# A change to a kernel

A Trainium2 kernel in Tile for eight cores. Each change is traced through the code before it is run; then its result is given, and at the end why.

## The inputs

From the reference program:

~~~python
kernel_name = 'mk_cond_resid_d1_seqx_r2_6301cc'
_drawn_inputs = setup_float32
def setup_float32(seed: int=0):
    np.random.seed(seed)
    _w = jnp.asarray
    def _rec_inputs():
        import jax
        import jax.numpy as jnp
        _rk = jax.random.key(0)
        x = -0.0002928 + 1 * jax.random.normal(jax.random.fold_in(_rk, 1), (8, 512, 512), jnp.float32)
        _lenS = 512 - jax.random.randint(jax.random.fold_in(_rk, 7), (8,), 0, max(1, 512 // 4) + 1, jnp.int32)
        _lenS2 = 512 - jax.random.randint(jax.random.fold_in(_rk, 8), (8,), 0, max(1, 512 // 4) + 1, jnp.int32)
        cond_1024 = 0.0061147 + 1.02565 * jax.random.normal(jax.random.fold_in(_rk, 11), (8, 512), jnp.float32)
        return (x, cond_1024)
    x, cond_1024 = _rec_inputs()
    def _L0_cond_setup():
        import jax, jax.numpy as jnp
        import numpy as np
        D_MODEL = 512
        NUM_HEADS = 16
        HEAD_DIM = D_MODEL // NUM_HEADS
        def _split_heads(t):
            B, S, _ = t.shape
            return t.reshape(B, S, NUM_HEADS, HEAD_DIM).transpose(0, 2, 1, 3)
        key = jax.random.key(0)
        ks = jax.random.split(key, 8)
        B, S = (4, 512)
        scale = 1.0 / np.sqrt(D_MODEL)
        return {'x': jax.random.normal(ks[0], (B, S, D_MODEL), jnp.float32), 'tokens': jax.random.normal(ks[1], (B, 1, D_MODEL), jnp.float32), 'Wq': jax.random.normal(ks[2], (D_MODEL, D_MODEL), jnp.float32) * scale, 'bq': jnp.zeros((D_MODEL,), jnp.float32), 'Wk': jax.random.normal(ks[3], (D_MODEL, D_MODEL), jnp.float32) * scale, 'bk': jnp.zeros((D_MODEL,), jnp.float32), 'Wv': jax.random.normal(ks[4], (D_MODEL, D_MODEL), jnp.float32) * scale, 'bv': jnp.zeros((D_MODEL,), jnp.float32)}
    _L0_cond_all = _L0_cond_setup()
    _L0_cond_in = {k: v for k, v in _L0_cond_all.items() if k in ('Wq', 'bq', 'Wk', 'bk', 'Wv', 'bv')}
    del _L0_cond_all
    return {'x': x, 'cond_1024': cond_1024, 'L0_cond_Wq': _L0_cond_in['Wq'], 'L0_cond_bq': _L0_cond_in['bq'], 'L0_cond_Wk': _L0_cond_in['Wk'], 'L0_cond_bk': _L0_cond_in['bk'], 'L0_cond_Wv': _L0_cond_in['Wv'], 'L0_cond_bv': _L0_cond_in['bv']}
def setup_float32(seed=0):
    import zlib
    import numpy as np
    out = dict(_drawn_inputs(seed))
    spreads = {'L0_cond_bq': (0.0, 0.38), 'L0_cond_bk': (0.0, 0.8), 'L0_cond_bv': (0.0, 0.1)}
    factors = {}
    for name, (base, spread) in spreads.items():
        noise = np.random.default_rng([zlib.crc32(name.encode()), seed]).standard_normal(out[name].shape)
        drawn = base * np.exp(spread * noise) if base else spread * noise
        out[name] = jnp.asarray(drawn.astype(out[name].dtype))
    for name, factor in factors.items():
        out[name] = (out[name] * factor).astype(out[name].dtype)
    return out
def setup_inputs():
    return {k: jnp.asarray(v).astype(jnp.bfloat16) for k, v in setup_float32(0).items()}
~~~

## The kernel

This version passes the check below.

~~~python
import math
import concourse.bass as bass
from concourse import mybir
from concourse.libnrt import (
    PhysicalAddress,
    get_dma_mask_from_physical,
    logical_to_physical_core_id,
)
from concourse.masks import make_identity
BF = mybir.dt.bfloat16
F32 = mybir.dt.float32
ACT = mybir.ActivationFunctionType
ALU = mybir.AluOpType
ENG = mybir.EngineType
R = 8
S = 512
D = 512
H = 16
HD = 32
P = 128
NT = S // P
NG = 4
ARMS = 128
HP = P // 2
NREC = (NG * NT + 1) * 4
SUM_MIN, SUM_MAX = 1e-25, 1e25
C2 = 2 * P
def input_shard_spec():
    return {}
def _peer(arm, rank):
    lg = arm.logical - arm.logical % 8 + rank
    phys = logical_to_physical_core_id(lg, node_id_4=arm.node_id_4, trn_type="TRN2")
    return PhysicalAddress.from_phys(phys, node_id=arm.node_id_4)
def _mask(arm, src, dst):
    return get_dma_mask_from_physical(_peer(arm, src).phys, _peer(arm, dst).phys)
def kernel(tc, ins, outs):
    nc = tc.nc
    x, cond = ins["x"], ins["cond_1024"]
    wq, wk, wv = ins["L0_cond_Wq"], ins["L0_cond_Wk"], ins["L0_cond_Wv"]
    bq, bv = ins["L0_cond_bq"], ins["L0_cond_bv"]
    ov = outs[0][:, :, :].rearrange("r (t p) d -> p t r d", p=P)
    scale = 1.0 / math.sqrt(HD)
    with (
        tc.sbuf_pool(name="const", bufs=1) as const,
        tc.sbuf_pool(name="work", bufs=3) as work,
        tc.sbuf_pool(name="probs", bufs=20) as probs,
        tc.psum_pool(name="ps_s", bufs=3) as ps_s,
        tc.psum_pool(name="ps_m", bufs=2) as ps_m,
    ):
        recv_a = [const.tile([P, R, 2, C2], BF, name=f"recv_a{k}") for k in range(2)]
        recv_b = [const.tile([P if k < NT - 1 else HP, R, C2], BF, name=f"recv_b{k}") for k in range(NT + 1)]
        xT = const.tile([P, NT, S], BF, name="xT")
        w0T = [const.tile([P, NT, P], BF, name=f"w0T{k}") for k in range(2)]
        wqT = const.tile([P, NT, D - P], BF, name="wqT")
        wkT = const.tile([P, NT, D - P], BF, name="wkT")
        wvT = const.tile([P, NT, D], BF, name="wvT")
        w0 = const.tile([P, 2, D], BF, name="w0")
        xs = const.tile([P, NT, D], BF, name="xs")
        bvb = const.tile([P, D], BF, name="bvb")
        xb = const.tile([P, NT, D], F32, name="xb")
        xs2 = const.tile([HP, C2], BF, name="xs2")
        xb2 = const.tile([HP, C2], F32, name="xb2")
        tT = const.tile([P, NT], BF, name="tT")
        bqT = const.tile([P, NT], BF, name="bqT")
        vsb = [const.tile([P, NT, H // 2, HD + 1], BF, name=f"vsb{c}") for c in range(2)]
        ident = const.tile([P, P], BF, name="ident")
        junk = const.tile([P, S], BF, name="junk")
        dummy = const.tile([P, 1], F32, name="dummy")
        recs = const.tile([P, NREC], F32, name="recs")
        in_range = const.tile([P, NREC], F32, name="in_range")
        flags = const.tile([P, R], F32, name="flags")
        xn = const.tile([P, NT, D], BF, name="xn")
        q_all = const.tile([P, NG, S], BF, name="q_all")
        k_all = const.tile([P, NG, S], BF, name="k_all")
        v_all = const.tile([P, NT, H, HD + 1], BF, name="v_all")
        ones = const.tile([P, 1], F32, name="ones")
        unsafe = const.tile([1, 1], mybir.dt.int32, name="unsafe")
        def piece_a(q):
            return recv_a[q // 2][:, 0, q % 2]
        h = S // 2
        nc.vector.memset(dummy[:], 0.0)
        with tc.manual_schedule(engines={ENG.SP, ENG.Pool, ENG.Activation}):
            nc.sync.dma_start(w0[:, 1], wk[0:P, :])
            nc.scalar.dma_start(w0[:, 0], wq[0:P, :])
            make_identity(nc, ident[:])
            for arm in tc.SwitchCoreId([ENG.SP, ENG.Pool], n=ARMS):
                me = arm.logical % R
                nc.sync.dma_start_transpose(xT[:, :, 0:h], x[me, 0:h])
                nc.sync.dma_start_transpose(xT[:, :, h:], x[me, h:])
                nc.gpsimd.dma_start(
                    tT[:], cond[me].rearrange("(t p) -> p t", p=P), allow_slow_non_contiguous=True
                )
            nc.scalar.activation(dummy[:], dummy[:], ACT.Exp)
            nc.scalar.dma_start(bqT[:], bq[:].rearrange("(t p) -> p t", p=P), allow_slow_non_contiguous=True)
            nc.sync.dma_start_transpose(wkT[:], wk[P:D, :])
            nc.sync.dma_start_transpose(wqT[:], wq[P:D, :])
            nc.sync.dma_start_transpose(wvT[:], wv[:, :])
            for arm in tc.SwitchCoreId([ENG.SP], n=ARMS):
                me = arm.logical % R
                nc.sync.dma_start(xs[:], x[me].rearrange("(t p) d -> p t d", p=P))
                nc.sync.dma_start(xs2[:], x[me, S - HP :, C2:])
            nc.sync.dma_start(bvb[:], bv[:].partition_broadcast(P))
        nc.vector.memset(junk[:], 0.0)
        nc.gpsimd.memset(recs[HP:, NREC - 8 :], 1.0)
        nc.gpsimd.memset(flags[:], float(NREC))
        nc.gpsimd.memset(ones[:], 1.0)
        for c in range(2):
            nc.gpsimd.memset(vsb[c][:, :, :, HD : HD + 1], 1.0)
        for t in range(NT):
            nc.gpsimd.tensor_tensor(xb[:, t], xs[:, t], bvb[:], op=ALU.add)
        nc.gpsimd.tensor_tensor(xb2[:], xs2[:], bvb[0:HP, C2:], op=ALU.add)
        qT = [const.tile([P, S], BF, name=f"qT{g}") for g in range(NG)]
        kT = [const.tile([P, S], BF, name=f"kT{g}") for g in range(NG)]
        pts = {}
        def w_cols(n, g):
            if g == 0:
                return w0T[n]
            return (wqT, wkT)[n][:, :, (g - 1) * P : g * P]
        def proj(n, g, lo=0, hi=S, ps=None):
            w = w_cols(n, g)
            ps = ps_m.tile([P, hi - lo], F32, name="ps", tag="m") if ps is None else ps
            for kt in range(NT):
                nc.tensor.matmul(ps[:], w[:, kt], xT[:, kt, lo:hi], start=kt == 0, stop=kt == NT - 1)
            if n == 0:
                for a, b in ((lo, lo + P), (lo + P, hi)):
                    if a < b:
                        nc.vector.tensor_scalar(
                            qT[g][:, a:b], ps[:, a - lo : b - lo], qb[:, g : g + 1], None, op0=ALU.add
                        )
            elif g == 0:
                nc.scalar.copy(kT[g][:, lo:hi], ps[:])
            else:
                nc.vector.tensor_copy(kT[g][:, lo:hi], ps[:])
        def bias_q(g0, g1, pb=None):
            if pb is None:
                pb = ps_m.tile([P, NG], F32, name="pb", tag="m")
            for g in range(g0, g1):
                w = w_cols(0, g)
                for kt in range(NT):
                    nc.tensor.matmul(pb[:, g : g + 1], w[:, kt], tT[:, kt : kt + 1], start=kt == 0, stop=kt == NT - 1)
            nc.vector.scalar_tensor_tensor(
                qb[:, g0:g1], bqT[:, g0:g1], 2.0, pb[:, g0:g1], op0=ALU.mult, op1=ALU.add
            )
        def proj_v(t0, c):
            cs = slice(c * C2, (c + 1) * C2)
            pv = ps_m.tile([P, 2, C2], F32, name="pv", tag="m")
            for t in range(2):
                ts = slice((t0 + t) * P, (t0 + t + 1) * P)
                for kt in range(NT):
                    nc.tensor.matmul(
                        pv[:, t], xT[:, kt, ts], wvT[:, kt, cs], start=kt == 0, stop=kt == NT - 1, skip_group_check=True
                    )
            nc.vector.tensor_copy(
                vsb[c][:, t0 : t0 + 2, :, 0:HD], pv[:].rearrange("p t (h d) -> p t h d", d=HD)
            )
        def scores(i):
            g, q = divmod(i, NT)
            s = [ps_s.tile([P, 2, NT, P], F32, name="s") for _ in range(2)]
            pts[i] = [probs.tile([P, 2, NT, P], BF, name="pt") for _ in range(2)]
            for kt in range(NT):
                for hh in range(4):
                    r = slice(hh * HD, (hh + 1) * HD)
                    nc.tensor.matmul(
                        s[hh // 2][:, hh % 2, kt],
                        kT[g][r, kt * P : (kt + 1) * P],
                        qT[g][r, q * P : (q + 1) * P],
                        start=True,
                        stop=True,
                        skip_group_check=True,
                    )
            for qs in [slice(0, P)] if i < NG * NT - 1 else [slice(0, HP), slice(HP, P)]:
                for j in range(2):
                    nc.scalar.activation(pts[i][j][:, :, :, qs], s[j][:, :, :, qs], ACT.Exp, scale=scale)
        def weigh(*units):
            n = P if units[0][1] is None else HP
            if units[0][0] == 3 * NT - 1:
                acc = ps_s.tile([P, 1, 4, HD + 1], F32, name="acc", tag="s")
            else:
                acc = ps_m.tile([n, len(units), 4, HD + 1], F32, name="acc", tag="m")
            for u, (i, k) in enumerate(units):
                lo = (k or 0) * HP
                for hh in range(4):
                    for kt in range(NT):
                        nc.tensor.matmul(
                            acc[:, u, hh],
                            pts[i][hh // 2][:, hh % 2, kt, lo : lo + n],
                            vsb[i // NT // 2][:, kt, 4 * (i // NT % 2) + hh],
                            start=kt == 0,
                            stop=kt == NT - 1,
                            skip_group_check=True,
                        )
            c0 = 4 * (units[0][0] + (units[0][1] or 0))
            rec = recs[0:n, c0 : c0 + 4 * len(units)].rearrange("p (u h o) -> p u h o", h=4, o=1)
            nc.vector.reciprocal(rec, acc[:, :, :, HD : HD + 1])
            tmp = work.tile([n, len(units), 4, HD], F32, name="tmp")
            nc.vector.tensor_tensor(
                tmp[:], acc[:, :, :, 0:HD], rec.broadcast_to([n, len(units), 4, HD]), op=ALU.mult
            )
            for u, (i, k) in enumerate(units):
                g, q = divmod(i, NT)
                cs = slice((g % 2) * P, (g % 2 + 1) * P)
                add = nc.vector if i >= 3 * NT else nc.gpsimd
                if g < 2:
                    parts = [(slice(0, n), piece_a(q), xb[:, q])]
                elif q < NT - 1:
                    parts = [(slice(0, n), recv_b[q][:, 0], xb[:, q])]
                elif k is None:
                    parts = [
                        (slice(j * HP, (j + 1) * HP), recv_b[q + j][:, 0], xb[j * HP : (j + 1) * HP, q]) for j in range(2)
                    ]
                else:
                    parts = [(slice(0, n), recv_b[q + k][:, 0], xb2[:] if k else xb[0:HP, q])]
                for rows, dst, res in parts:
                    if res.shape[1] == D:
                        res = res[:, g * P : (g + 1) * P]
                    else:
                        res = res[:, cs]
                    add.tensor_tensor(dst[:, cs], tmp[rows, u].rearrange("p h d -> p (h d)"), res, op=ALU.add)
        qb = const.tile([P, NG], F32, name="qb")
        with tc.collective(replica_groups=[list(range(R))], shared_outs=[t[:] for t in recv_a + recv_b + [flags]], sems=10) as cc:
            done = cc.sems[8]
            def exchange(*pieces):
                for arm in tc.SwitchCoreId([ENG.Pool, ENG.SP], n=ARMS):
                    me = arm.logical % R
                    if me == 0 and pieces[0][0] == 0:
                        cc.wait_entry_barrier(synchronizes=[t[:] for t in recv_a + recv_b + [flags]])
                    for slot, buf, stores in pieces:
                        if me:
                            to = _peer(arm, 0)
                            cc.remote_dma(
                                buf(me),
                                buf(0),
                                remote_sem=cc.sems[slot],
                                local_sem=done,
                                pid=to.pnc,
                                routing_id=to.rid,
                                dma_engine_mask=_mask(arm, me, 0),
                            )
                        else:
                            n = sum(bin(_mask(arm, r, 0)).count("1") for r in range(1, R))
                            cc.wait_inc(cc.sems[slot], n, acquire=[src for _, src in stores])
                            for dst, src in stores:
                                if dst is None:
                                    continue
                                nc.sync.dma_start(dst, src)
            def send_a(k):
                exchange(
                    (
                        k,
                        lambda r: recv_a[k][:, r].rearrange("p t c -> p (t c)"),
                        [(ov[:, 2 * k + t, :, 0:C2], recv_a[k][:, :, t]) for t in range(2)],
                    )
                )
            def send_b(q):
                exchange((2 + q, lambda r: recv_b[q][:, r], [(ov[:, q, :, C2:D], recv_b[q][:])]))
            def send_b2():
                def half(j):
                    rows = slice(j * HP, (j + 1) * HP)
                    return 4 + j, lambda r: recv_b[2][rows, r], [(ov[rows, 2, :, C2:D], recv_b[2][rows])]
                exchange(half(0), half(1))
            def send_b3(j):
                b = recv_b[3 + j]
                exchange((6 + j, lambda r: b[:, r], [(ov[j * HP : (j + 1) * HP, 3, :, C2:D], b[:])]))
            with tc.manual_schedule(engines={ENG.PE, ENG.Activation, ENG.DVE}):
                def spin(n):
                    warm = ps_m.tile([P, h], F32, name="warm", tag="m")
                    for _ in range(n):
                        nc.tensor.matmul(warm[:], junk[:, 0:P], junk[:, 0:h], start=True, stop=True)
                spin(10)
                for n in (1, 0):
                    tp = ps_s.tile([P, 2, NT, P], BF, name="s")
                    for kt in range(NT):
                        nc.tensor.transpose(tp[:, 0, kt], w0[:, n, kt * P : (kt + 1) * P], ident[:])
                    nc.vector.tensor_copy(w0T[n][:], tp[:, 0])
                first = ps_s.tile([P, 2, NT, P], F32, name="s")
                for _ in range(2):
                    nc.tensor.matmul(
                        first[:, 1].rearrange("p t c -> p (t c)")[:, 0:h], junk[:, 0:P], junk[:, 0:h], start=True, stop=True
                    )
                proj(1, 0, 0, h)
                bias_q(0, 1, first[:, 0, 0])
                proj(0, 0, 0, P)
                proj(1, 0, h, S, first[:, 1].rearrange("p t c -> p (t c)")[:, 0:h])
                scores(0)
                proj(0, 0, P, S)
                plan = {
                    0: [(proj, 1, 1)],
                    1: [(bias_q, 1, NG), (proj, 0, 1)],
                    2: [(proj_v, 0, 0)],
                    3: [(proj_v, 2, 0)],
                    4: [(proj, 1, 2)],
                    5: [(proj, 0, 2)],
                    6: [(weigh, (0, None), (1, None)), (weigh, (2, None), (3, None))],
                    7: [(weigh, (4, None), (5, None)), (send_a, 0)],
                    8: [(proj, 1, 3), (weigh, (6, None), (7, None)), (send_a, 1)],
                    9: [(proj, 0, 3)],
                    10: [(proj_v, 0, 1)],
                    11: [(proj_v, 2, 1)],
                    12: [(weigh, (8, None))],
                    13: [(weigh, (9, None))],
                    14: [(weigh, (10, None)), (weigh, (14, None)), (send_b2,), (weigh, (11, None)), (spin, 2)],
                    15: [(weigh, (15, 0)), (send_b3, 0), (weigh, (15, 1)), (send_b3, 1)],
                }
                early = {13: [(weigh, (12, None)), (send_b, 0)], 14: [(weigh, (13, None)), (send_b, 1)]}
                for w in range(NG * NT):
                    for f, *a in early.get(w, []):
                        f(*a)
                    if w + 1 < NG * NT:
                        scores(w + 1)
                    for f, *a in plan[w]:
                        f(*a)
            nc.vector.tensor_scalar(in_range[:], recs[:], 1.0 / SUM_MAX, 1.0 / SUM_MIN, op0=ALU.max, op1=ALU.min)
            nc.vector.scalar_tensor_tensor(
                in_range[:], in_range[:], 1.0, recs[:], op0=ALU.mult, op1=ALU.is_equal, accum_out=flags[:, 0:1]
            )
            exchange((9, lambda r: flags[:, r : r + 1], [(None, flags[:])]))
            for arm in tc.SwitchCoreId([ENG.Pool], n=ARMS):
                me = arm.logical % R
                if me:
                    cc.wait_inc(
                        done,
                        9 * bin(_mask(arm, me, 0)).count("1"),
                        acquire_for_writing=[t[:, 0] for t in recv_a + recv_b],
                        block_collective=True,
                    )
        total = ps_m.tile([1, R], F32, name="total", tag="m")
        nc.tensor.matmul(total[:], ones[:], flags[:], start=True, stop=True)
        count = work.tile([1, 1], F32, name="count")
        nc.vector.tensor_reduce(count[:], total[:], axis=mybir.AxisListType.X, op=ALU.add)
        nc.vector.tensor_scalar(unsafe[:], count[:], float(R * P * NREC), None, op0=ALU.not_equal)
        redo = nc.values_load(unsafe[0:1, 0:1], min_val=0, max_val=1)
        with tc.If(redo > 0):
            nc.gpsimd.memset(v_all[:, :, :, HD : HD + 1], 1.0)
            with tc.For_i(0, R, 1) as b:
                nc.gpsimd.dma_start(xn[:], x[bass.ds(b, 1)].rearrange("o (t p) d -> p (o t) d", p=P))
                nc.gpsimd.dma_start(
                    tT[:], cond[bass.ds(b, 1)].rearrange("o (t p) -> p (o t)", p=P), allow_slow_non_contiguous=True
                )
                with tc.For_i(0, NT, 1) as t:
                    ts = bass.ds(t * P, P)
                    xt = ps_m.tile([P, NT, P], BF, name="xt", tag="m")
                    for kt in range(NT):
                        nc.tensor.transpose(xt[:, kt], xn[:, bass.ds(t, 1), kt * P : (kt + 1) * P], ident[:])
                    nc.vector.tensor_copy(xT[:, :, ts], xt[:])
                    va = ps_m.tile([P, D], F32, name="va", tag="m")
                    for kt in range(NT):
                        nc.tensor.matmul(va[:], xT[:, kt, ts], wvT[:, kt], start=kt == 0, stop=kt == NT - 1)
                    nc.vector.tensor_copy(
                        v_all[:, bass.ds(t, 1), :, 0:HD], va[:].rearrange("p (o h d) -> p o h d", o=1, d=HD)
                    )
                bias_q(0, NG, ps_m.tile([P, NG], F32, name="pb", tag="m"))
                for g in range(NG):
                    for n in range(2):
                        ps = ps_m.tile([P, S], F32, name="ps", tag="m")
                        for kt in range(NT):
                            nc.tensor.matmul(ps[:], w_cols(n, g)[:, kt], xT[:, kt], start=kt == 0, stop=kt == NT - 1)
                        if n == 0:
                            nc.vector.tensor_scalar(q_all[:, g], ps[:], qb[:, g : g + 1], None, op0=ALU.add)
                        else:
                            nc.vector.tensor_copy(k_all[:, g], ps[:])
                with tc.For_i(0, NT, 1) as q, tc.For_i(0, NG, 1) as g:
                    row = work.tile([P, P], BF, name="row")
                    res = work.tile([P, P], F32, name="res")
                    gs, g1, q1 = bass.ds(g * P, P), bass.ds(g, 1), bass.ds(q, 1)
                    nc.vector.tensor_tensor(res[:], xn[:, q1, gs], bvb[:, gs], op=ALU.add)
                    for hh in range(4):
                        r = slice(hh * HD, (hh + 1) * HD)
                        sc = ps_s.tile([P, S], F32, name="sc", tag="s")
                        qh = work.tile([HD, P], BF, name="qh")
                        kh = work.tile([HD, S], BF, name="kh")
                        nc.vector.tensor_copy(qh[:], q_all[r, g1, bass.ds(q * P, P)].rearrange("p o c -> p (o c)"))
                        nc.gpsimd.tensor_copy(kh[:], k_all[r, g1, :].rearrange("p o c -> p (o c)"))
                        nc.tensor.matmul(sc[:], qh[:], kh[:], start=True, stop=True)
                        peak = work.tile([P, 1], F32, name="peak")
                        nc.vector.tensor_reduce(peak[:], sc[:], axis=mybir.AxisListType.X, op=ALU.max)
                        nc.vector.tensor_scalar(peak[:], peak[:], -scale, None, op0=ALU.mult)
                        pr = work.tile([P, S], BF, name="pr")
                        nc.scalar.activation(pr[:], sc[:], ACT.Exp, bias=peak[:], scale=scale)
                        prt = ps_m.tile([P, NT, P], BF, name="prt", tag="m")
                        for kt in range(NT):
                            nc.tensor.transpose(prt[:, kt], pr[:, kt * P : (kt + 1) * P], ident[:])
                        prs = work.tile([P, NT, P], BF, name="prs")
                        nc.vector.tensor_copy(prs[:], prt[:])
                        av = ps_m.tile([P, HD + 1], F32, name="av", tag="m")
                        for kt in range(NT):
                            nc.tensor.matmul(
                                av[:], prs[:, kt], v_all[:, kt, bass.ds(g * 4 + hh, 1)], start=kt == 0, stop=kt == NT - 1
                            )
                        inv = work.tile([P, 1], F32, name="inv")
                        nc.vector.reciprocal(inv[:], av[:, HD : HD + 1])
                        nc.vector.scalar_tensor_tensor(
                            row[:, r], av[:, 0:HD], inv[:], res[:, r], op0=ALU.mult, op1=ALU.add
                        )
                    nc.gpsimd.dma_start(
                        outs[0][bass.ds(b, 1), bass.ds(q * P, P), gs].rearrange("o p d -> p (o d)"), row[:]
                    )
~~~

## The check

Each version is built for the chip and then run in the instruction-level simulator with its race detector on. The run must end, and the outputs must be finite and agree with the reference within bounds. A version can fail by a data race, a semaphore race, a deadlock, NaN or inf, wrong values, a read of memory that it has not written, or a refusal by the build. The simulator fills memory that was never written with NaN and refuses most reads of bytes that still belong to an earlier tile. Tile gives a tile its slot at its first write; tiles of one tag take their slots in the order in which the code first writes them, while other ready work may be reordered; a deadlock over slots is found when the kernel is built.

## Change 1, to the kernel above

~~~diff
--- before.py
+++ after.py
@@ -22,8 +22,10 @@
 NG = 4
 ARMS = 128
 HP = P // 2
+HS = S // 2
+XW = S + 8
 NREC = (NG * NT + 1) * 4
-SUM_MIN, SUM_MAX = 1e-25, 1e25
+SUM_MIN, SUM_MAX = 1e-30, 1e30
 C2 = 2 * P
 def input_shard_spec():
     return {}
@@ -43,13 +45,13 @@
     with (
         tc.sbuf_pool(name="const", bufs=1) as const,
         tc.sbuf_pool(name="work", bufs=3) as work,
-        tc.sbuf_pool(name="probs", bufs=20) as probs,
-        tc.psum_pool(name="ps_s", bufs=3) as ps_s,
+        tc.sbuf_pool(name="probs", bufs=1) as probs,
+        tc.psum_pool(name="ps_s", bufs=2) as ps_s,
         tc.psum_pool(name="ps_m", bufs=2) as ps_m,
     ):
         recv_a = [const.tile([P, R, 2, C2], BF, name=f"recv_a{k}") for k in range(2)]
         recv_b = [const.tile([P if k < NT - 1 else HP, R, C2], BF, name=f"recv_b{k}") for k in range(NT + 1)]
-        xT = const.tile([P, NT, S], BF, name="xT")
+        xT = const.tile([P, NT, XW], BF, name="xT")
         w0T = [const.tile([P, NT, P], BF, name=f"w0T{k}") for k in range(2)]
         wqT = const.tile([P, NT, D - P], BF, name="wqT")
         wkT = const.tile([P, NT, D - P], BF, name="wkT")
@@ -60,7 +62,6 @@
         xb = const.tile([P, NT, D], F32, name="xb")
         xs2 = const.tile([HP, C2], BF, name="xs2")
         xb2 = const.tile([HP, C2], F32, name="xb2")
-        tT = const.tile([P, NT], BF, name="tT")
         bqT = const.tile([P, NT], BF, name="bqT")
         vsb = [const.tile([P, NT, H // 2, HD + 1], BF, name=f"vsb{c}") for c in range(2)]
         ident = const.tile([P, P], BF, name="ident")
@@ -77,7 +78,6 @@
         unsafe = const.tile([1, 1], mybir.dt.int32, name="unsafe")
         def piece_a(q):
             return recv_a[q // 2][:, 0, q % 2]
-        h = S // 2
         nc.vector.memset(dummy[:], 0.0)
         with tc.manual_schedule(engines={ENG.SP, ENG.Pool, ENG.Activation}):
             nc.sync.dma_start(w0[:, 1], wk[0:P, :])
@@ -85,10 +85,10 @@
             make_identity(nc, ident[:])
             for arm in tc.SwitchCoreId([ENG.SP, ENG.Pool], n=ARMS):
                 me = arm.logical % R
-                nc.sync.dma_start_transpose(xT[:, :, 0:h], x[me, 0:h])
-                nc.sync.dma_start_transpose(xT[:, :, h:], x[me, h:])
+                nc.sync.dma_start_transpose(xT[:, :, HS:S], x[me, 0:HS])
+                nc.sync.dma_start_transpose(xT[:, :, 0:HS], x[me, HS:])
                 nc.gpsimd.dma_start(
-                    tT[:], cond[me].rearrange("(t p) -> p t", p=P), allow_slow_non_contiguous=True
+                    xT[:, :, S], cond[me].rearrange("(t p) -> p t", p=P), allow_slow_non_contiguous=True
                 )
             nc.scalar.activation(dummy[:], dummy[:], ACT.Exp)
             nc.scalar.dma_start(bqT[:], bq[:].rearrange("(t p) -> p t", p=P), allow_slow_non_contiguous=True)
@@ -111,79 +111,94 @@
         nc.gpsimd.tensor_tensor(xb2[:], xs2[:], bvb[0:HP, C2:], op=ALU.add)
         qT = [const.tile([P, S], BF, name=f"qT{g}") for g in range(NG)]
         kT = [const.tile([P, S], BF, name=f"kT{g}") for g in range(NG)]
-        pts = {}
+        where = {}
         def w_cols(n, g):
             if g == 0:
                 return w0T[n]
             return (wqT, wkT)[n][:, :, (g - 1) * P : g * P]
-        def proj(n, g, lo=0, hi=S, ps=None):
+        def proj(n, g, half):
             w = w_cols(n, g)
-            ps = ps_m.tile([P, hi - lo], F32, name="ps", tag="m") if ps is None else ps
+            c0, c1 = (0, HS) if half else (HS, S + (n == 0))
+            ps = ps_m.tile([P, HS + 1], F32, name="ps", tag="m")
             for kt in range(NT):
-                nc.tensor.matmul(ps[:], w[:, kt], xT[:, kt, lo:hi], start=kt == 0, stop=kt == NT - 1)
+                nc.tensor.matmul(ps[:, 0 : c1 - c0], w[:, kt], xT[:, kt, c0:c1], start=kt == 0, stop=kt == NT - 1)
+            ts = slice(half * HS, (half + 1) * HS)
             if n == 0:
-                for a, b in ((lo, lo + P), (lo + P, hi)):
-                    if a < b:
-                        nc.vector.tensor_scalar(
-                            qT[g][:, a:b], ps[:, a - lo : b - lo], qb[:, g : g + 1], None, op0=ALU.add
-                        )
-            elif g == 0:
-                nc.scalar.copy(kT[g][:, lo:hi], ps[:])
+                if not half:
+                    nc.vector.scalar_tensor_tensor(
+                        qb[:, g : g + 1], bqT[:, g : g + 1], 2.0, ps[:, HS : HS + 1], op0=ALU.mult, op1=ALU.add
+                    )
+                nc.vector.tensor_scalar(qT[g][:, ts], ps[:, 0:HS], qb[:, g : g + 1], None, op0=ALU.add)
+            elif g == 0 and not half:
+                nc.scalar.copy(kT[g][:, ts], ps[:, 0:HS])
             else:
-                nc.vector.tensor_copy(kT[g][:, lo:hi], ps[:])
-        def bias_q(g0, g1, pb=None):
-            if pb is None:
-                pb = ps_m.tile([P, NG], F32, name="pb", tag="m")
-            for g in range(g0, g1):
-                w = w_cols(0, g)
-                for kt in range(NT):
-                    nc.tensor.matmul(pb[:, g : g + 1], w[:, kt], tT[:, kt : kt + 1], start=kt == 0, stop=kt == NT - 1)
-            nc.vector.scalar_tensor_tensor(
-                qb[:, g0:g1], bqT[:, g0:g1], 2.0, pb[:, g0:g1], op0=ALU.mult, op1=ALU.add
-            )
-        def proj_v(t0, c):
-            cs = slice(c * C2, (c + 1) * C2)
-            pv = ps_m.tile([P, 2, C2], F32, name="pv", tag="m")
-            for t in range(2):
-                ts = slice((t0 + t) * P, (t0 + t + 1) * P)
-                for kt in range(NT):
+                nc.vector.tensor_copy(kT[g][:, ts], ps[:, 0:HS])
+        def proj_v(t, c):
+            c0 = (t * P + HS) % S
+            pv = ps_m.tile([P, C2], F32, name="pv", tag="m")
+            for kt in range(NT):
+                nc.tensor.matmul(
+                    pv[:], xT[:, kt, c0 : c0 + P], wvT[:, kt, c * C2 : (c + 1) * C2], start=kt == 0, stop=kt == NT - 1
+                )
+            nc.vector.tensor_copy(vsb[c][:, t, :, 0:HD], pv[:].rearrange("p (h d) -> p h d", d=HD))
+        def block(g, kts, qts):
+            return [(4 * g + hh, kts, qts) for hh in range(4)]
+        lo2, hi2, all4 = (0, 1), (2, 3), (0, 1, 2, 3)
+        banks = [b for kts, qts in ((lo2, lo2), (lo2, hi2), (hi2, lo2), (hi2, hi2)) for b in block(0, kts, qts)]
+        for g, qts in ((1, lo2), (1, hi2), (2, lo2), (3, lo2), (2, hi2)):
+            banks += block(g, lo2, qts) + block(g, hi2, qts)
+        banks += block(3, all4, (2,)) + block(3, all4, (3,))
+        tiles = [banks[0:2], banks[2:4], banks[4:6]]
+        tiles += [banks[b : b + 3] for b in range(6, len(banks) - 4, 3)]
+        tiles += [banks[-4:-1], banks[-1:]]
+        sc_of, pt_of = {}, {}
+        def scores(i):
+            tile = tiles[i]
+            if i == len(tiles) - 1:
+                sc = ps_m.tile([P, 1, S], F32, name="sl", tag="m")
+            else:
+                sc = ps_s.tile([P, 3, S], F32, name="s")
+            sc_of[i] = sc
+            pt_of[i] = probs.tile([P, len(tile), S], BF, name=f"pt{i}")
+            for m in range(len(tile[0][1])):
+                for b, (hd, kts, qts) in enumerate(tile):
+                    if m >= len(kts):
+                        continue
+                    r = slice(hd % 4 * HD, (hd % 4 + 1) * HD)
+                    n = len(qts) * P
                     nc.tensor.matmul(
-                        pv[:, t], xT[:, kt, ts], wvT[:, kt, cs], start=kt == 0, stop=kt == NT - 1, skip_group_check=True
-                    )
-            nc.vector.tensor_copy(
-                vsb[c][:, t0 : t0 + 2, :, 0:HD], pv[:].rearrange("p t (h d) -> p t h d", d=HD)
-            )
-        def scores(i):
-            g, q = divmod(i, NT)
-            s = [ps_s.tile([P, 2, NT, P], F32, name="s") for _ in range(2)]
-            pts[i] = [probs.tile([P, 2, NT, P], BF, name="pt") for _ in range(2)]
-            for kt in range(NT):
-                for hh in range(4):
-                    r = slice(hh * HD, (hh + 1) * HD)
-                    nc.tensor.matmul(
-                        s[hh // 2][:, hh % 2, kt],
-                        kT[g][r, kt * P : (kt + 1) * P],
-                        qT[g][r, q * P : (q + 1) * P],
+                        sc[:, b, m * n : (m + 1) * n],
+                        kT[hd // 4][r, kts[m] * P : (kts[m] + 1) * P],
+                        qT[hd // 4][r, qts[0] * P : (qts[0] + len(qts)) * P],
                         start=True,
                         stop=True,
                         skip_group_check=True,
                     )
-            for qs in [slice(0, P)] if i < NG * NT - 1 else [slice(0, HP), slice(HP, P)]:
-                for j in range(2):
-                    nc.scalar.activation(pts[i][j][:, :, :, qs], s[j][:, :, :, qs], ACT.Exp, scale=scale)
+                    for j, q in enumerate(qts):
+                        where[hd, kts[m], q] = (i, b, m * n + j * P)
+        def exps(i, rows=slice(0, P)):
+            n = len(tiles[i])
+            if rows == slice(0, P):
+                nc.scalar.activation(pt_of[i][:], sc_of[i][:, 0:n], ACT.Exp, scale=scale)
+            else:
+                dst, src = (
+                    a.rearrange("p b (k q) -> p (b k) q", q=P)[:, :, rows] for a in (pt_of[i][:], sc_of[i][:, 0:n])
+                )
+                nc.scalar.activation(dst, src, ACT.Exp, scale=scale)
         def weigh(*units):
             n = P if units[0][1] is None else HP
-            if units[0][0] == 3 * NT - 1:
-                acc = ps_s.tile([P, 1, 4, HD + 1], F32, name="acc", tag="s")
+            if units[0] in ((NG * NT - 2, None), (NG * NT - 1, 1)):
+                acc = ps_s.tile([n, 1, 4, HD + 1], F32, name="acc", tag="s")
             else:
                 acc = ps_m.tile([n, len(units), 4, HD + 1], F32, name="acc", tag="m")
             for u, (i, k) in enumerate(units):
                 lo = (k or 0) * HP
                 for hh in range(4):
                     for kt in range(NT):
+                        pt, b, col = where[i // NT * 4 + hh, kt, i % NT]
                         nc.tensor.matmul(
                             acc[:, u, hh],
-                            pts[i][hh // 2][:, hh % 2, kt, lo : lo + n],
+                            pt_of[pt][:, b, col + lo : col + lo + n],
                             vsb[i // NT // 2][:, kt, 4 * (i // NT % 2) + hh],
                             start=kt == 0,
                             stop=kt == NT - 1,
@@ -251,8 +266,10 @@
                         [(ov[:, 2 * k + t, :, 0:C2], recv_a[k][:, :, t]) for t in range(2)],
                     )
                 )
-            def send_b(q):
-                exchange((2 + q, lambda r: recv_b[q][:, r], [(ov[:, q, :, C2:D], recv_b[q][:])]))
+            def send_b01():
+                def piece(q):
+                    return 2 + q, lambda r: recv_b[q][:, r], [(ov[:, q, :, C2:D], recv_b[q][:])]
+                exchange(piece(0), piece(1))
             def send_b2():
                 def half(j):
                     rows = slice(j * HP, (j + 1) * HP)
@@ -263,52 +280,59 @@
                 exchange((6 + j, lambda r: b[:, r], [(ov[j * HP : (j + 1) * HP, 3, :, C2:D], b[:])]))
             with tc.manual_schedule(engines={ENG.PE, ENG.Activation, ENG.DVE}):
                 def spin(n):
-                    warm = ps_m.tile([P, h], F32, name="warm", tag="m")
+                    warm = ps_m.tile([P, HS], F32, name="warm", tag="m")
                     for _ in range(n):
-                        nc.tensor.matmul(warm[:], junk[:, 0:P], junk[:, 0:h], start=True, stop=True)
+                        nc.tensor.matmul(warm[:], junk[:, 0:P], junk[:, 0:HS], start=True, stop=True)
                 spin(10)
                 for n in (1, 0):
-                    tp = ps_s.tile([P, 2, NT, P], BF, name="s")
+                    tp = ps_s.tile([P, NT, P], BF, name="tp", tag="s")
                     for kt in range(NT):
-                        nc.tensor.transpose(tp[:, 0, kt], w0[:, n, kt * P : (kt + 1) * P], ident[:])
-                    nc.vector.tensor_copy(w0T[n][:], tp[:, 0])
-                first = ps_s.tile([P, 2, NT, P], F32, name="s")
-                for _ in range(2):
-                    nc.tensor.matmul(
-                        first[:, 1].rearrange("p t c -> p (t c)")[:, 0:h], junk[:, 0:P], junk[:, 0:h], start=True, stop=True
-                    )
-                proj(1, 0, 0, h)
-                bias_q(0, 1, first[:, 0, 0])
-                proj(0, 0, 0, P)
-                proj(1, 0, h, S, first[:, 1].rearrange("p t c -> p (t c)")[:, 0:h])
+                        nc.tensor.transpose(tp[:, kt], w0[:, n, kt * P : (kt + 1) * P], ident[:])
+                    nc.vector.tensor_copy(w0T[n][:], tp[:])
+                spin(2)
+                proj(1, 0, 0)
+                proj(0, 0, 0)
                 scores(0)
-                proj(0, 0, P, S)
-                plan = {
-                    0: [(proj, 1, 1)],
-                    1: [(bias_q, 1, NG), (proj, 0, 1)],
-                    2: [(proj_v, 0, 0)],
-                    3: [(proj_v, 2, 0)],
-                    4: [(proj, 1, 2)],
-                    5: [(proj, 0, 2)],
-                    6: [(weigh, (0, None), (1, None)), (weigh, (2, None), (3, None))],
-                    7: [(weigh, (4, None), (5, None)), (send_a, 0)],
-                    8: [(proj, 1, 3), (weigh, (6, None), (7, None)), (send_a, 1)],
-                    9: [(proj, 0, 3)],
-                    10: [(proj_v, 0, 1)],
-                    11: [(proj_v, 2, 1)],
-                    12: [(weigh, (8, None))],
-                    13: [(weigh, (9, None))],
-                    14: [(weigh, (10, None)), (weigh, (14, None)), (send_b2,), (weigh, (11, None)), (spin, 2)],
-                    15: [(weigh, (15, 0)), (send_b3, 0), (weigh, (15, 1)), (send_b3, 1)],
-                }
-                early = {13: [(weigh, (12, None)), (send_b, 0)], 14: [(weigh, (13, None)), (send_b, 1)]}
-                for w in range(NG * NT):
-                    for f, *a in early.get(w, []):
+                exps(0)
+                plan = [
+                    [(proj, 0, 0, 1)],
+                    [(proj, 1, 0, 1)],
+                    [(proj, 1, 1, 0)],
+                    [(proj, 0, 1, 0)],
+                    [(proj, 1, 1, 1), (proj_v, 0, 0)],
+                    [(proj, 0, 1, 1), (proj_v, 1, 0)],
+                    [(proj_v, 2, 0), (proj_v, 3, 0)],
+                    [(proj, 1, 2, 0), (weigh, (0, None))],
+                    [(proj, 0, 2, 0), (weigh, (1, None))],
+                    [(proj, 1, 2, 1), (weigh, (4, None))],
+                    [(proj, 1, 3, 0), (weigh, (5, None)), (send_a, 0)],
+                    [(proj, 0, 3, 0), (weigh, (2, None))],
+                    [(proj, 1, 3, 1), (weigh, (3, None))],
+                    [(proj, 0, 2, 1), (weigh, (6, None))],
+                    [(proj_v, 0, 1), (weigh, (7, None)), (send_a, 1)],
+                    [(proj_v, 1, 1), (proj, 0, 3, 1)],
+                    [(proj_v, 2, 1), (proj_v, 3, 1)],
+                    [(weigh, (8, None), (9, None))],
+                    [(weigh, (12, None), (13, None)), (send_b01,)],
+                    [(spin, 4)],
+                ]
+                n = len(tiles)
+                for w, fill in enumerate(plan):
+                    scores(w + 1)
+                    exps(w + 1)
+                    for f, *a in fill:
                         f(*a)
-                    if w + 1 < NG * NT:
-                        scores(w + 1)
-                    for f, *a in plan[w]:
-                        f(*a)
+                scores(n - 2)
+                weigh((10, None), (11, None))
+                scores(n - 1)
+                for rows in (slice(0, HP), slice(HP, P)):
+                    for i in (n - 2, n - 1):
+                        exps(i, rows)
+                weigh((14, None))
+                send_b2()
+                for k in range(2):
+                    weigh((15, k))
+                    send_b3(k)
             nc.vector.tensor_scalar(in_range[:], recs[:], 1.0 / SUM_MAX, 1.0 / SUM_MIN, op0=ALU.max, op1=ALU.min)
             nc.vector.scalar_tensor_tensor(
                 in_range[:], in_range[:], 1.0, recs[:], op0=ALU.mult, op1=ALU.is_equal, accum_out=flags[:, 0:1]
@@ -334,7 +358,9 @@
             with tc.For_i(0, R, 1) as b:
                 nc.gpsimd.dma_start(xn[:], x[bass.ds(b, 1)].rearrange("o (t p) d -> p (o t) d", p=P))
                 nc.gpsimd.dma_start(
-                    tT[:], cond[bass.ds(b, 1)].rearrange("o (t p) -> p (o t)", p=P), allow_slow_non_contiguous=True
+                    xT[:, :, S : S + 1],
+                    cond[bass.ds(b, 1)].rearrange("o (t p) -> p t o", p=P),
+                    allow_slow_non_contiguous=True,
                 )
                 with tc.For_i(0, NT, 1) as t:
                     ts = bass.ds(t * P, P)
@@ -348,12 +374,18 @@
                     nc.vector.tensor_copy(
                         v_all[:, bass.ds(t, 1), :, 0:HD], va[:].rearrange("p (o h d) -> p o h d", o=1, d=HD)
                     )
-                bias_q(0, NG, ps_m.tile([P, NG], F32, name="pb", tag="m"))
+                pb = ps_m.tile([P, NG], F32, name="pb", tag="m")
+                for g in range(NG):
+                    for kt in range(NT):
+                        nc.tensor.matmul(
+                            pb[:, g : g + 1], w_cols(0, g)[:, kt], xT[:, kt, S : S + 1], start=kt == 0, stop=kt == NT - 1
+                        )
+                nc.vector.scalar_tensor_tensor(qb[:], bqT[:], 2.0, pb[:], op0=ALU.mult, op1=ALU.add)
                 for g in range(NG):
                     for n in range(2):
                         ps = ps_m.tile([P, S], F32, name="ps", tag="m")
                         for kt in range(NT):
-                            nc.tensor.matmul(ps[:], w_cols(n, g)[:, kt], xT[:, kt], start=kt == 0, stop=kt == NT - 1)
+                            nc.tensor.matmul(ps[:], w_cols(n, g)[:, kt], xT[:, kt, 0:S], start=kt == 0, stop=kt == NT - 1)
                         if n == 0:
                             nc.vector.tensor_scalar(q_all[:, g], ps[:], qb[:, g : g + 1], None, op0=ALU.add)
                         else:
~~~

### Trace

1. Diff, in order:
   - Constants: `HS`=256, `XW`=520, `SUM_MIN`/`SUM_MAX` 1e-30/1e30.
   - Pools: `probs` bufs 20 to 1 (one tag per tile), `ps_s` bufs 3 to 2.
   - `xT` widened to [128,4,520]; token halves swapped; `cond` now in column `S`; `tT` gone.
   - `proj` by halves, q bias folded into it; `proj_v` per t.
   - `banks`, `tiles` and `exps` are new; `scores` and `weigh` use a dictionary `where`.
   - `send_b01` joins slots 2 and 3; new plan; fallback reads bias input from `xT[:, kt, S:S+1]`.

2. PSUM space. `[P, 3, S]` F32 is 6144 bytes, 3 banks; two slots give 6. `ps_m` tiles are at most one bank (`[P, 1, S]` is 2048 bytes), two slots. 6+2=8, exactly the bank count. The explicit `tag="s"` on `tp` and `acc` shares the tag that the score tiles use. Space fits.

3. SBUF. `probs` holds 64 banks of 1024 bytes, 64 KiB, against 40 KiB before. The const tiles come to roughly 99 KiB and work to about 20 KiB, well under 208 KiB.

4. Is the swapped `xT` read consistently? Tokens 0..255 go to columns 256..511, tokens 256..511 to 0..255. `c0, c1 = (0, HS) if half else (HS, S + (n == 0))`: half 0 reads 256..511, plus column 512 for q; half 1 reads 0..255. `proj_v` uses `(t * P + HS) % S`: t=0 gives 256, t=2 gives 0. All agree. The q matmul has 257 columns, under 512. `qb[:, g:g+1]` is written in half 0 before either half's `tensor_scalar` reads it.

5. Is the transposed destination aligned? A row of `xT` is 1040 bytes, so kt=1 of the first transpose starts at 1040+512=1552, which is 48.5 times 32. The Trainium skill's page "DMA: Bandwidth & Descriptors" gives 32-byte SBUF alignment for the transpose. Whether each kt's start is tested, or only the operand's start at 512, is not printed; this remains a possible refusal, not a demonstrated one.

6. Bank list by index:
   - 0-15: group 0, four blocks of four.
   - 16-23: g1 low q; 24-31: g1 high q; 32-39: g2 low q; 40-47: g3 low q; 48-55: g2 high q. Each has four `lo2` banks, then four `hi2` banks.
   - 56-59: `(12+hh, all4, (2,))`; 60-63: `(12+hh, all4, (3,))`.

   The total is 16+40+8=64. Tiles: three of two (0-5), then `range(6, 60, 3)` gives 18 of three, then 60-62 and 63: 23 tiles. The plan has 20 entries, so the loop emits `scores(1)`..`scores(20)`; 0, 21 and 22 are outside. The count closes.

7. Are projections written before scores read them?
   - Tile 2 (4,5) needs the second q half of group 0, placed at w=0, while `scores(2)` is at w=1.
   - Tile 3 (6,7,8) needs the second k half of group 0, from w=1.
   - Tile 7 (18-20) needs the second k half of group 1, from w=4; emitted at w=6.
   - Tile 11 (30-32) needs group 2's first halves, from w=7 and w=8; emitted at w=10.
   - Tile 14 (39-41) needs group 3's first halves, w=10 and w=11; emitted at w=13.
   - Tile 19 (54-56) needs the second q half of group 3, from w=15; emitted at w=18.

   Every producer precedes its reader.

8. The inner loop of `scores`. The trip count comes from the first bank: `for m in range(len(tile[0][1])):`, with `if m >= len(kts): continue` for shorter banks. Does every tile's first bank have the longest `kts`?
   - Tile 0: both banks `lo2`; m = 0,1; n=256; columns 0..511 written.
   - Tile 10 (27-29): all of length 2; full.
   - Tile 20 (57-59) and tile 21 (60-62): all `all4`; m = 0..3 with n=128; 512 columns.
   - Tile 19 starts at 54 (54 = 6+16*3). Banks 54 and 55 are g2 `hi2`, length 2; bank 56 is `(12, all4, (2,))`, length 4.

   For tile 19, `len(tile[0][1])` is 2. Bank 56 (b=2, n=128) therefore gets m=0 and m=1 only: columns 0..255. The `continue` covers only a shorter bank, not a longer one, so columns 256..511 have no matmul.

9. Consequences of step 8, in trace order. `where[hd, kts[m], q]` is filled inside the same loop, so head 12, q=2 gets keys (12,0,2) and (12,1,2) only. No other bank carries head 12 with q=2: 40 and 44 have q 0,1, and 60 has q 3. So (12,2,2) and (12,3,2) never exist.
   - `exps(19)` at w=18 activates `sc_of[i][:, 0:n]` with n=3, including the 256 unwritten columns of this tile. In a run, that would be a read of another tile's leftovers.
   - `weigh((14, None))` then looks up `pt, b, col = where[i // NT * 4 + hh, kt, i % NT]`: i=14 gives 14//4*4+0=12, kt, 2. At kt=2 the lookup raises `KeyError` while Python traces the kernel, before any simulation.

10. Other `weigh` lookups. Unit 0 at w=7 uses banks 0-3 and 8-11 (tiles 0, 1, 3, 4), present. Units 8,9 at w=17 use 32-39, tiles up to 14. Units 12,13 at w=18 use 40-47, tiles 14-16. Units 10,11 use 48-55, tiles 17-19, whose `hi2` entries are written. Only unit 14 is short.

11. Row-tile collisions: each bank carries one `hd`, hence one 32-row strip, so two row tiles never write one bank within a score tile.

12. Exchange counts: a0, a1, b0, b1, two for b2, two for b3, flags: nine remote DMAs, matching `9 * bin(...)`. Units 8, 9, 12, 13 precede `send_b01`; 10 and 14 precede `send_b2`; 11 precedes `send_b3`. No missing producer. `piece(q)` binds its own q for the lambda.

13. Fallback: it rewrites `xT` columns 0..511 in token order and reads `xT[:, kt, 0:S]`; its `cond` DMA shapes are [128,4,1] on both sides. Nothing fails there.

14. Ranking. The missing bank-56 matmuls break two things: a read of unwritten score columns, visible only in a run, and a missing dictionary key, which stops tracing on every schedule. The key is met first, since no kernel exists to simulate. The alignment doubt of step 5 would also belong to the build. The forecast is that the build fails at `weigh((14, None))`.

Verdict before the run: the build refuses it (chance of passing: 4 in 100).

### Result

The version was refused by the build.

~~~text
AssertionError: DMA transpose output [[2080, 128], [520, 4], [1, 256]] ([step, size] per dimension) must address, in order, exactly what the instruction writes: on each of 128 partitions, 4 run(s) of 256 consecutive elements, one per 128 source columns. Each run starts 512 elements after the one before: the output's middle step rounded toward 0 to a multiple of 16, or 0 with no middle dimension or one of size 1. A contiguous [128, 4, 256] output always matches.
~~~

## Trying a fix

The printed output pattern has rows of 2080 elements (4 × 520), a middle step of 520 and 256-element runs: it is `xT[:, :, HS:S]` or its sibling. The transpose rounds 520 down to a multiple of 16, so it would start runs 512 apart, while the tile places them 520 apart. `XW = S + 8` in change 1 set this off. A repair needs a row width above 512 that is a multiple of 16. `XW = S + 16` gives 528 and keeps `cond` in column `S` for both transposes. The second fault is the one of steps 8 and 9: in tile 19 the trip count comes from bank 54, so bank 56 lacks its last two key blocks. The longest `kts` of the tile must set the count.

~~~diff
--- before.py
+++ after.py
@@ -24,5 +24,5 @@
 HP = P // 2
 HS = S // 2
-XW = S + 8
+XW = S + 16
 NREC = (NG * NT + 1) * 4
 SUM_MIN, SUM_MAX = 1e-30, 1e30
@@ -161,5 +161,5 @@
             sc_of[i] = sc
             pt_of[i] = probs.tile([P, len(tile), S], BF, name=f"pt{i}")
-            for m in range(len(tile[0][1])):
+            for m in range(max(len(kts) for _, kts, _ in tile)):
                 for b, (hd, kts, qts) in enumerate(tile):
                     if m >= len(kts):
~~~

Each partition row becomes 2112 elements with a middle step of 528, which is 33 times 16, so both transposes match their runs. It costs 64 bytes more per partition. Tile 19 now writes all 512 columns of bank 56 and the lookups of unit 14 exist; the `continue` still guards banks 54 and 55. PSUM stays at eight banks. The remaining risk is a fault in later code that the early refusal hid, such as the strided last exponentials or the joined sends. Chance of passing: 79 in 100.

The patched version passed the check.

The run confirms both hunks together; neither was tested alone, and the patched version was not run on a chip. The patch cures both faults. It gives up 64 bytes per partition, and no overlap or part of the change. "A repair needs a row width above 512" is too strong: `cond` in its own tile, as `tT` before, would let `xT` return to 512 columns, but would take back part of the change.

## Why change 1 failed

The deciding rule comes from the message: the transpose places its runs at the middle step rounded toward 0 to a multiple of 16. Before the change, `xT` had rows of `S` columns, which fits the rule.

The second fault has its own rule: a loop shared by the banks of a tile must run to the longest `kts`. In the kernel before, every head of a unit ran over all `NT` key blocks.

On a chip. The build refuses this version, so no program exists and nothing reaches a chip.

The trace in hindsight. A build refusal was foreseen, but from another cause; step 5 held the deciding doubt and left it open as "a possible refusal, not a demonstrated one". The result settles it for the step between the runs: the message rounds that step, and 520 elements of 2 bytes are 1040 bytes, no multiple of 32.

Step 14 is false in "the build fails at `weigh((14, None))`", and its "The key is met first" holds only against the read in a run: the transposes are traced long before any `weigh`, and the assertion stopped there, so the key was never looked up.

Step 3 is false in "work to about 20 KiB": the tags sum to about 5.1 KB, times 3 about 15 KiB; the space still fits.

Steps 8 and 9 hold. No run showed their fault by itself, since the patched version mends it together with the row width.

To carry over. When a tile that receives a DMA transpose is widened to carry an extra column, check that the output's middle step is still a multiple of 16 elements for a 2-byte dtype (a middle dimension of size 1 sets no such condition), and rank such a doubt by where its instruction is traced.
